# A change to a kernel

A Trainium2 kernel in raw Bass. Each change is traced through the code before it is run; then its result is given, and at the end why.

## The inputs

From the reference program:

~~~python
kernel_name = 'mk_metaformer_d1_conv_nchw1024_r4_c70659'
~~~

The reference program's inputs, by name, type and shape:

~~~text
x: float32 [8, 256, 32, 32]
L0_conv_in_proj_w: float32 [768, 256]
L0_conv_in_proj_b: float32 [768]
L0_conv_dw_w: float32 [256, 1, 3]
L0_conv_dw_b: float32 [256]
L0_conv_dbc_w: float32 [34, 256]
L0_conv_dbc_b: float32 [34]
L0_conv_A_log: float32 [2, 8]
L0_conv_Dparam: float32 [2]
L0_conv_mobius: float32 [2, 4]
L0_conv_out_proj_w: float32 [256, 256]
L0_conv_out_proj_b: float32 [256]
L0_ffn_gate_w: float32 [256, 8]
L0_ffn_gate_b: float32 [8]
L0_ffn_expert_w: float32 [8, 256, 256]
L0_ffn_expert_b: float32 [8, 256]
~~~

## The kernel

This version passes the check below. Parts that the changes do not touch are left out, as marked.

~~~python
import math
from contextlib import ExitStack
import concourse.bass as bass
from concourse import mybir
F32 = mybir.dt.float32
F32R = mybir.dt.float32r
I32 = mybir.dt.int32
U32 = mybir.dt.uint32
ALU = mybir.AluOpType
ACT = mybir.ActivationFunctionType
AX = mybir.AxisListType
P = 128
# ... lines 13 to 18 left out
        self.sem, self.per, self.start = sem, per, start
    def at(self, unit, k):
        return unit * self.per + k + self.start
# ... lines 22 to 28 left out
        self.engine, self.counts, self.unit, self.k = engine, counts, unit, 0
# ... lines 30 to 36 left out
def metaformer(nc, x, in_w, in_b, dw_w, dw_b, dbc_w, dbc_b, a_log, d_par, mobius, out_w, out_b,
               gate_w, gate_b, exp_w, exp_b, out):
    NB, C, H, W = x.shape
    N = H * W
    HEADS, S = a_log.shape
# ... lines 42 to 49 left out
    RW = P + R
# ... lines 51 to 61 left out
    with ExitStack() as ctx:
# ... lines 63 to 94 left out
        before = sb("before", [P, P])
# ... lines 96 to 162 left out
        bank = [ctx.enter_context(nc.psum_tensor(f"bank{i}", [P, 512], F32)) for i in range(8)]
# ... lines 164 to 167 left out
        staged = [[v.rearrange("p a c -> p (a c)").rearrange("p (t c) -> p t c", c=HEADS * RW) for v in xr[0:2]],
# ... lines 169 to 185 left out
        x3h, x3l = ((v[:, :, HALF:2 * HALF],
                     rlf[:, i * KC * HALF:(i + 1) * KC * HALF].rearrange("p (k n) -> p k n", k=KC))
                    for i, v in enumerate((xhl[:, 0], xhl[:, 1])))
# ... lines 189 to 242 left out
        cols_out = signal("cols_out", 1)
        cols_copied = signal("cols_copied", 1)
# ... lines 245 to 248 left out
        w_ready = signal("w_ready", 4)
# ... lines 250 to 289 left out
        r3_full = [signal(f"r3_full{i}", E // 2) for i in range(TPH)]
        r3_free = [signal(f"r3_free{i}", E // 2) for i in range(TPH)]
        y_gated = signal("y_gated", KC)
        z_ready = signal("z_ready", KC)
        zh_ready = signal("zh_ready", KC)
        zl_ready = signal("zl_ready", KC)
        t_ready = signal("t_ready", KC)
        stats3 = signal("stats3", 1)
        std3 = signal("std3", 1)
        xn3_ready = signal("xn3_ready", TPH)
        x3h_ready = signal("x3h_ready", KC)
        soft_in = signal("soft_in", 1)
        soft_exp = signal("soft_exp", 1)
        w3_ready = signal("w3_ready", 1)
        out_stored = signal("out_stored", 16)
        dve3_soft = signal("dve3_soft", 8)
        dve3 = signal("dve3", 2 * TPH + 2)
        dve3_ffn = signal("dve3_ffn", TPH * (E // 2))
        block = ctx.enter_context(nc.Block())
        CHUNKS = NG * NT
        S_BANK, BC_BANK, A_BANK, B_BANK, SY_BANK = 0, 1, 4, 5, 6
        X_BANKS, XN_BANKS, D_BANK, R_BANKS = (0, 1, 4, 5), (4, 5, 0, 1), 7, (6, 4, 5, 6)
        WEXP_PARTS = 4
        FRONT_BANKS = (5, 4)
        def row_bank(b, f):
            return R_BANKS[f] if b + 1 < NB else (6, 6, 7, 6)[f]
        def chunks(body):
            for q in range(CHUNKS):
                body(q)
        def bc(ap, axis, n):
            shape = list(ap.shape)
            shape.insert(axis, n)
            return ap.unsqueeze(axis).broadcast_to(shape)
        def rows_of_all_stored(engine, b):
            for i in range(2):
                engine.wait_ge(rows_stored[i].sem, rows_stored[i].at((b + 1 - i) // 2, 0))
        def part_waits(engine):
            engine.sem_inc(parted, 1)
        def token_rows(dst, i):
            return dst[:, i * GB:(i + 1) * GB, :].rearrange("p b c -> p (b c)")
        def dt_of(c):
            return xr[c.row][:, :, P]
        def split3(hi_lo_w, hi_lo_x):
            return ((hi_lo_w[0], hi_lo_x[0]), (hi_lo_w[0], hi_lo_x[1]), (hi_lo_w[1], hi_lo_x[0]))
        @block.sync
        def _(sync):
            def load_x(b):
                sync.dma_start(xin[:, :, :], x_v[b]).then_inc(xin_ready.sem, 16)
            def transposed(b):
                for i in range(2):
                    sync.wait_ge(x_full[i].sem, x_full[i].at(b, 2))
            sync.dma_start(mob[:, :, :].rearrange("p h q -> p (h q)"),
                           mobius.rearrange("h q -> (h q)").partition_broadcast(P)).then_inc(mob_in, 16)
            load_x(0)
            sync.dma_start(win_raw, in_w.rearrange("(m p) c -> p m c", p=P)).then_inc(win_in, 16)
            sync.dma_start(wout_raw, out_w.rearrange("(m p) c -> p m c", p=P)).then_inc(win_in, 16)
            sync.dma_start(dbcraw[:, :], dbc_w).then_inc(win_in, 16)
            for dst, src in (
                (inb[:, :], in_b.rearrange("(m p) -> p m", p=P)),
                (dww[:, :, :], dw_w.rearrange("(k p) o t -> p k (o t)", p=P)),
                (dwb[:, :], dw_b.rearrange("(k p) -> p k", p=P)),
                (dbcb[:, :, :].rearrange("p h r -> p (h r)"), dbc_b.partition_broadcast(P)),
                (acol[:, :, :].rearrange("p h s -> p (h s)"), a_log.rearrange("h s -> (h s)").partition_broadcast(P)),
                (gateraw[:, :, :], gate_w.rearrange("(k p) e -> p k e", p=P)),
                (expb[:, :], exp_b),
                (outb[:, :], out_b.rearrange("(k p) -> p k", p=P)),
                (gateb[:, :], gate_b.partition_broadcast(P)),
                (dpar[:, :], d_par.partition_broadcast(P)),
            ):
                sync.dma_start(dst, src).then_inc(small_in, 16)
            transposed(0)
            load_x(1)
            def load_experts(j):
                sync.dma_start(wexp_raw[j % 2], exp_w.rearrange("e (k p) d -> p (e k) d", p=P)[:, 4 * j:4 * j + 4, :]).then_inc(
# ... lines 364 to 373 stand in the diff
                sync.wait_ge(rows_split.sem, rows_split.at(c.q, 1))
                sync.wait_ge(bc_loaded.sem, bc_loaded.at(c.q, 0))
                sync.dma_start(bc_d[c.two], r6[:, :, :].bitcast(F32)).then_inc(bc_stored.sem, 16)
                sync.wait_ge(bc_stored.sem, bc_stored.at(c.q, 16))
                if c.q == 1:
                    sync.wait_ge(cr_zero[1], 5)
                part_waits(sync)
                src = bc_d[c.two].rearrange("(s t) r c -> t r s c", t=ST)
                for t in range(ST):
                    sync.dma_start(cr[c.two][6 * t:6 * t + 6, :, t * SUB:(t + 1) * SUB].bitcast(F32),
                                   src[t, :, :, P:P + SUB]).then_inc(bc_loaded.sem, 16)
                sync.dma_start(bl[c.two][0:6 * ST, :, :].bitcast(F32), bc_d[c.two].rearrange("(s t) r c -> t r s c", t=ST)[
                    :, :, :, 0:P]).then_inc(bc_loaded.sem, 16)
            def batch(b):
                if b == NB - 2:
                    for h in range(HEADS):
                        sync.wait_ge(order_stored[h], 16 * NT)
                        sync.dma_start(turn[h * SUB:(h + 1) * SUB, :, :].rearrange("p q i -> p (q i)"),
                                       order_d.rearrange("(h n p) w -> p h n w", h=HEADS, p=SUB)[:, h, :, 0]).then_inc(
                            order_loaded, 16)
                if b + 2 < NB:
                    transposed(b + 1)
                    load_x(b + 2)
                if b == 1:
                    sync.wait_ge(score_ready, 2)
                    sync.dma_start(score_d.rearrange("h (t p) -> p h t", p=P), score[:, :, :]).then_inc(scores_moved, 16)
                    sync.wait_ge(scores_moved, 16)
                    for h in range(HEADS):
                        sync.dma_start(srow[h], score_d[h].partition_broadcast(P)).then_inc(scores_moved, 16)
                if 0 < b < NB - 1:
                    store_rows(b - 1)
                if b in (2, 3):
                    sync.wait_ge(wexp_low, b - 1)
                    load_experts(b)
                for hf in range(2):
                    sync.wait_ge(mm_used[hf].sem, mm_used[hf].at(b, 2 * KC))
                sync.dma_start(rg_d[b, :, 0:KC * N], rg[:, 0:KC, :].rearrange("p k n -> p (k n)")).then_inc(
                    res_stored.sem, 16)
                if b == NB - 1:
                    sync.wait_ge(cr_zero[0], 4)
                    sync.wait_ge(kbd_zero, 3)
                    spread(Chunk(0))
                sync.wait_ge(gate_ready.sem, gate_ready.at(b, KC))
                sync.dma_start(rg_d[b, :, KC * N:2 * KC * N], rg[:, KC:2 * KC, :].rearrange("p k n -> p (k n)")).then_inc(
                    gate_stored.sem, 16)
            for b in range(NB):
                batch(b)
            def store_y(c):
                for h in range(HEADS):
                    sync.wait_ge(y2_used[h].sem, y2_used[h].at(c.q, 1))
                sync.dma_start(y_d[c.q // NT][c.q % NT], ysb[c.two][:, :, :]).then_inc(
                    y_stored[c.two].sem, 16)
            def body(q):
                if q + 1 < CHUNKS:
                    if q:
                        sync.wait_ge(bc_full[1].sem, bc_full[1].at(q - 1, 3))
# ... lines 430 to 437 stand in the diff
                    sync.dma_start(xin[:, :, :], x_v[0]).then_inc(x3_ready.sem, 16)
                if q == CHUNKS - 5:
                    sync.wait_ge(res_stored.sem, res_stored.at(NB, 0))
                    sync.wait_ge(gate_stored.sem, gate_stored.at(NB, 0))
                    sync.wait_ge(rows_stored[1].sem, rows_stored[1].at(NB // 2, 0))
                    sync.dma_start(rg0, rg_d[0].rearrange("p (k n) -> p k n", n=N)[:, :, 0:HALF]).then_inc(rg0_ready, 16)
            chunks(body)
            sync.wait_ge(summed.sem, summed.at(CHUNKS, 0))
            sync.wait_ge(last_product.sem, last_product.at(CHUNKS, 0))
            sync.dma_start(rg[:, :, :].rearrange("p k n -> p (k n)"), rg_d[0]).then_inc(rg3_ready.sem, 16)
            store_y(Chunk(CHUNKS - 1))
            def batch3(b, ahead):
                if ahead:
                    sync.wait_ge(z_ready.sem, z_ready.at(2 * b + 2, 0))
                    sync.dma_start(rg[:, :, :].rearrange("p k n -> p (k n)"), rg_d[b + 1]).then_inc(
                        rg3_ready.sem, 16)
                    sync.wait_ge(t_ready.sem, t_ready.at(2 * b + 2, 0))
                    sync.dma_start(xin[:, :, :], x_v[b + 1]).then_inc(x3_ready.sem, 16)
                for hf in range(2):
                    for k in range(KC):
                        sync.wait_ge(res_free[k].sem, res_free[k].at(2 * b + hf, 1))
                    sync.dma_start(out_v[b, :, :, hf * HALF:(hf + 1) * HALF], osb).then_inc(out_stored.sem, 16)
            with sync.Fori(0, NB - 1) as b:
                batch3(b, True)
            batch3(NB - 1, False)
            sync.wait_ge(out_stored.sem, out_stored.at(2 * NB, 0))
        @block.gpsimd
        def _(pool):
            pool.memset(ident[:, :], 0.0).then_inc(pool_setup, 1)
            pool.memset(root[:, :], -0.5).then_inc(pool_setup, 1)
            pool.memset(euler[:, :], math.e).then_inc(pool_setup, 1)
            pool.memset(minus[:, :], -1.0).then_inc(pool_setup, 1)
            pool.iota(itok[:, :], [[P, NT]], base=0, channel_multiplier=1).then_inc(pool_setup, 1)
            pool.iota(itile[:, :], [[1, NT]], base=0, channel_multiplier=0).then_inc(pool_setup, 1)
            pool.iota(token[:, :, :], [[HEADS, NT], [1, HEADS]], base=0, channel_multiplier=NT * HEADS).then_inc(pool_setup, 1)
            pool.wait_ge(pool_setup, 7)
            pool.affine_select(out=ident[:, :], in_=ident[:, :], compare_op=ALU.not_equal, fill=1.0, base=0,
                               pattern=[[-1, P]], channel_multiplier=1).then_inc(pool_setup, 1)
            for m in (cumu, cuml, before):
                pool.memset(m[:, :], 1.0).then_inc(pool_setup, 1)
            pool.memset(same[:, :], 0.0).then_inc(pool_setup, 1)
            pool.memset(bwx[:, :], 0.0).then_inc(pool_setup, 1)
            pool.memset(cw[:, :], 0.0).then_inc(pool_setup, 1)
            pool.memset(r6[:, :, :].bitcast(F32), 0.0).then_inc(pool_setup, 1)
            def deviations(b):
                pool.wait_ge(stats_done.sem, stats_done.at(b, 1))
                pool.tensor_tensor(rstd[:, :], mv[:, :, 1], root[:, :], ALU.pow).then_inc(rstd_done.sem, 1)
            deviations(0)
            pool.wait_ge(pool_setup, 15)
            pool.affine_select(out=cumu[:, :], in_=cumu[:, :], compare_op=ALU.is_ge, fill=0.0, base=0,
                               pattern=[[1, P]], channel_multiplier=-1).then_inc(pool_setup, 1)
            for m in (cuml, before):
                pool.affine_select(out=m[:, :], in_=m[:, :], compare_op=ALU.is_ge, fill=0.0, base=-1,
                                   pattern=[[-1, P]], channel_multiplier=1).then_inc(pool_setup, 1)
            pool.wait_ge(pool_setup, 18)
            pool.memset(same[0:SUB, 0:SUB], 1.0).then_inc(pool_setup, 1)
            pool.wait_ge(pool_setup, 19)
            pool.memset(same[SUB:P, SUB:P], 1.0).then_inc(pool_setup, 1)
            pool.wait_ge(pool_setup, 20)
            pool.affine_select(out=cumu[:, SUB:P], in_=cumu[:, SUB:P], compare_op=ALU.is_ge, fill=0.0,
                               base=-SUB, pattern=[[0, SUB]], channel_multiplier=1).then_inc(pool_setup, 1)
            pool.affine_select(out=cuml[:, 0:SUB], in_=cuml[:, 0:SUB], compare_op=ALU.is_ge, fill=0.0,
                               base=SUB - 1, pattern=[[0, SUB]], channel_multiplier=-1).then_inc(pool_setup, 1)
            pool.wait_ge(weights_t, 6)
            pool.memset(ssm[:, :, 0:1], 0.0).then_inc(pads_done, 1)
            pool.memset(ssm[:, :, N + 1:N + 2], 0.0).then_inc(pads_done, 1)
            TERMS = 7
            def softplus_power(b):
                own = Steps(pool, soft_front, b)
                pool.wait_ge(neg_ready.sem, neg_ready.at(b, 2))
                own.did(pool.tensor_tensor(sp[:, 1, :], euler[:, :], sp[:, 0, :], ALU.pow))
                own.settle()
                own.did(pool.tensor_scalar(sp[:, 2, :], sp[:, 1, :], 2.0, None, ALU.add))
                own.settle()
                return own
# ... lines 513 to 540 left out
            def steps_and_rows(b):
                half = TPH * HEADS
                for hf, v in enumerate(staged[b % 2]):
# ... lines 544 to 546 left out
                for hf, v in enumerate(staged[b % 2]):
# ... lines 548 to 702 left out
        def _(act):
# ... lines 704 to 739 left out
            def stage_rows(b, lo, hi):
                act.wait_ge(rows_stored[b % 2].sem, rows_stored[b % 2].at(b // 2, 0))
                for f in range(lo, hi):
                    act.wait_ge(rows_full.sem, rows_full.at(b, f + 1))
                    act.activation(staged[b % 2][f // 2][:, 2 * (f % 2):2 * (f % 2) + 2, :].rearrange("p t (h c) -> p (t h) c", h=HEADS)[:, :, 0:P],
# ... lines 745 to 767 left out
            def columns(c):
                act.wait_ge(cols_out.sem, cols_out.at(c.q, 1))
                act.activation(cwt[c.four][:, :], bank[A_BANK][:, 0:P], ACT.Copy).then_inc(cols_copied.sem, 1)
            def store_rows(b):
                act.wait_ge(rows_ready.sem, rows_ready.at(b, 4))
                act.wait_ge(rows_staged.sem, rows_staged.at(b, 4))
                for hf, v in enumerate(staged[b % 2]):
                    act.dma_start(rows_d[b // GB][:, hf * TPH * HEADS:(hf + 1) * TPH * HEADS, b % GB, :],
                                  v.rearrange("p t (h c) -> p (t h) c", h=HEADS)).then_inc(rows_stored[b % 2].sem, 16)
            def batch(b):
# ... lines 778 to 792 left out
                if not ahead:
# ... lines 794 to 796 left out
                    store_rows(b - 1)
# ... lines 798 to 851 left out
            def body(q):
# ... lines 853 to 862 left out
                columns(c)
# ... lines 864 to 903 left out
            def last_chunks():
# ... lines 905 to 908 left out
                columns(c)
# ... lines 910 to 915 left out
                columns(last)
# ... lines 917 to 949 left out
        def _(pe):
# ... lines 951 to 990 left out
            def in_proj(b, par, lo, hi, halves=(0, 1)):
                for m in range(lo, hi):
                    for hf in halves:
# ... lines 994 to 996 left out
                                pe.wait_ge(xl_ready[k].sem, xl_ready[k].at(b, hf + 1))
                        pe.wait_ge(mm_used[hf].sem, mm_used[hf].at(b, m))
                        for n, (w, v) in enumerate(split3(win, (xb[par][:, 0], xb[par][:, 1]))):
                            for k in range(KC):
                                last = pe.matmul(bank[2 + hf][:, :], w[:, k, m * P:(m + 1) * P], v[:, k, cols],
                                                 start=(n + k == 0), stop=(n + k == 3))
                        last.then_inc(mm_full[hf].sem, 1)
            def dbc_by_tokens(b, lo=0, hi=NT):
                if lo == 0:
                    pe.wait_ge(xf_ready.sem, xf_ready.at(b, KC))
                    pe.wait_ge(dbc_used.sem, dbc_used.at(b, 0))
                for t in range(lo, hi):
                    for k in range(KC):
                        last = pe.matmul(bank[D_BANK][:, t * HEADS * R:(t + 1) * HEADS * R], xf[:, k, t * P:(t + 1) * P],
                                         wdbc[:, k, :], start=(k == 0), stop=(k == KC - 1))
                if hi == NT:
                    last.then_inc(dbc_full.sem, 1)
            def rows_by_tokens(b, lo, hi):
                for f in range(lo, hi):
                    if f in (0, 3):
                        pe.wait_ge(rows_staged.sem, rows_staged.at(b, 0 if f == 0 else (1 if b + 1 < NB else 2)))
                    elif b + 1 < NB:
                        pe.wait_ge(xl_ready[f - 1].sem, xl_ready[f - 1].at(b + 1, 1))
                    elif f == 1:
                        pe.wait_ge(rows_staged.sem, rows_staged.at(b, 1))
                    else:
                        pe.wait_ge(dbc_used.sem, dbc_used.at(b, 3))
                    for i in range(2):
                        t = 2 * f + i
                        for h in range(HEADS):
                            last = pe.transpose(bank[row_bank(b, f)][:, (HEADS * i + h) * P:(HEADS * i + h + 1) * P],
                                                xf[:, h, t * P:(t + 1) * P], ident[:, :])
                    last.then_inc(rows_full.sem, 1)
            def sums_of(c):
                pe.wait_ge(xr_ready[c.row].sem, xr_ready[c.row].at(c.turn4, 32))
                pe.wait_ge(args_ready.sem, args_ready.at(c.q, 0))
                if c.q:
                    pe.wait_ge(w_ready.sem, w_ready.at(c.q - 1, 4))
                if c.q > 1:
                    pe.wait_ge(h_ready.sem, h_ready.at(c.q - 2, 2))
                pe.matmul(bank[S_BANK][:, 0:ST], cumu[:, :], dt_of(c), start=True, stop=True)
                pe.matmul(bank[S_BANK][:, ST:2 * ST], cuml[:, :], dt_of(c), start=True, stop=True).then_inc(
                    s_full.sem, 1)
            def rows_of(c):
                pe.wait_ge(bt_ready.sem, bt_ready.at(c.q, 1))
                pe.wait_ge(args_ready.sem, args_ready.at(c.q, 1))
                if c.q:
                    pe.wait_ge(rows_split.sem, rows_split.at(c.q, 0))
                    pe.wait_ge(dec_ready.sem, dec_ready.at(c.q, 0))
                if c.q > 1:
                    pe.wait_ge(cols_copied.sem, cols_copied.at(c.q - 1, 0))
                part_waits(pe)
                for i in range(2):
                    pe.transpose(bank[A_BANK][0:S * ST, i * P:(i + 1) * P], bct[:, i].rearrange("p s t -> p (s t)"),
                                 ident[:, :])
                pe.matmul(bank[A_BANK][:, 2 * P:2 * P + 1], args[:, 0, :, :].rearrange("p t c -> p (t c)"), ends[:, :],
                          start=True, stop=True).then_inc(rows_out.sem, 1)
            def times_of(c):
                pe.wait_ge(dtri_ready.sem, dtri_ready.at(c.q, 1))
                pe.wait_ge(dist_set.sem, dist_set.at(c.q, 0))
                pe.matmul(bank[B_BANK][:, :], same[:, :], dtri[:, :, :].rearrange("p s n -> p (s n)"),
                          start=True, stop=False)
                pe.matmul(bank[B_BANK][:, :], identr[:, :], bigr[:, :, :].rearrange("p s n -> p (s n)"),
                          start=False, stop=True).then_inc(b_full.sem, 1)
            def states(c):
                pe.wait_ge(w_ready.sem, w_ready.at(c.q, 4))
                if c.q + 1 < CHUNKS:
                    pe.wait_ge(args_ready.sem, args_ready.at(c.q + 1, 1))
                for g in range(4):
                    rows = slice(PART * g, PART * (g + 1))
                    for e in range(2):
                        last = pe.matmul(bank[S_BANK][rows, 3 * P:4 * P], bwx[:, e * P + PART * g:e * P + PART * (g + 1)],
                                         xr[c.row][:, 2 * g + e, 0:P], start=(e == 0), stop=(e == 1))
                last.then_inc(st_full.sem, 1)
            def columns(c):
                if c.q + 1 < CHUNKS:
                    pe.wait_ge(rows_split.sem, rows_split.at(c.q + 1, 1))
                    pe.wait_ge(dec_ready.sem, dec_ready.at(c.q + 1, 1))
                pe.wait_ge(w_ready.sem, w_ready.at(c.q, 4))
                pe.transpose(bank[A_BANK][:, 0:P], cw[:, :], ident[:, :]).then_inc(cols_out.sem, 1)
            def batch(b):
                par, ahead = b % 2, b + 1 < NB
                if b == 0:
                    in_proj(b, par, 0, 1)
                if ahead:
                    x_by_tokens(b + 1)
                if ahead:
                    in_proj(b, par, 1, 5)
                    normalised_x(b + 1)
                    in_proj(b, par, 5, MI, (0,))
                    dbc_by_tokens(b, 0, TPH)
                    in_proj(b, par, 5, MI, (1,))
                    dbc_by_tokens(b, TPH, NT)
                    rows_by_tokens(b, 0, 2)
                    in_proj(b + 1, 1 - par, 0, 1, (0,))
                    rows_by_tokens(b, 2, 4)
                    in_proj(b + 1, 1 - par, 0, 1, (1,))
                else:
                    in_proj(b, par, 1, 3)
                    pe.wait_ge(consts_ready, 1)
                    pe.wait_ge(rows_staged.sem, rows_staged.at(b - 1, 4))
                    sums_of(Chunk(0))
                    in_proj(b, par, 3, 4)
                    rows_of(Chunk(0))
                    times_of(Chunk(0))
                    in_proj(b, par, 4, 5)
                    dbc_by_tokens(b)
                    in_proj(b, par, 5, MI)
                    sums_of(Chunk(1))
                    rows_of(Chunk(1))
                    states(Chunk(0))
            pe.wait_ge(pool_setup, 8)
            x_by_tokens(0)
            weights()
            pe.wait_ge(weights_split, 1)
            normalised_x(0)
            pe.wait_ge(weights_split, 2)
            for b in range(NB):
                batch(b)
            def products(c, lo, hi):
                for s in range(lo, hi):
                    if s == 0:
                        pe.wait_ge(bc_loaded.sem, bc_loaded.at(c.q + 1, 0))
                        if c.q == 0:
                            pe.wait_ge(dskip_ready, 4)
                    if c.q == 0 and s in (1, 2):
                        pe.wait_ge(mm_used[s - 1].sem, mm_used[s - 1].at(NB, 0))
                    if s == 1:
                        pe.wait_ge(k_ready.sem, k_ready.at(c.q, 0))
                    pe.wait_ge(bc_used[s % 3].sem, bc_used[s % 3].at(c.q, s // 3))
                    pe.matmul(bank[BC_BANK + s % 3][:, :], bl[c.two][:, s, :], cr[c.two][:, s, :], start=True,
                              stop=True).then_inc(bc_full[s % 3].sem, 1)
            def y_states(c, i):
                pe.wait_ge(hx_ready.sem, hx_ready.at(c.q, 1))
                pe.wait_ge(y2_used[i].sem, y2_used[i].at(c.q, 0))
                pe.matmul(bank[SY_BANK + i][:, :], cwt[c.four][:, :],
                          hx[c.two][:, GB * i:GB * (i + 1), :].rearrange("p t c -> p (t c)"),
                          start=True, stop=False, skip_group_check=True)
            def y_kernel(c, i):
                pe.wait_ge(k_ready.sem, k_ready.at(c.q, 2))
                for b in range(GB):
                    last = pe.matmul(bank[SY_BANK + i][:, b * P:(b + 1) * P], kbd[:, GB * i + b, :],
                                     xr[c.row][:, GB * i + b, 0:P],
                                     start=False, stop=(b == GB - 1), skip_group_check=True)
                last.then_inc(y2_full[i].sem, 1)
            def y_of(c, i):
                y_states(c, i)
                y_kernel(c, i)
# ... lines 1145 to 1155 stand in the diff
                    out_proj(0, FRONT_BANKS)
                if q:
                    y_of(Chunk(q - 1), 0)
                else:
                    rows_by_tokens(NB - 1, 0, 1)
                products(c, 4, 6)
                if q == CHUNKS - 2:
                    first_y_by_channels(1)
                if q:
                    y_of(Chunk(q - 1), 1)
                else:
                    rows_by_tokens(NB - 1, 1, 4)
                if q + 2 < CHUNKS:
                    sums_of(Chunk(q + 2))
                products(c, 6, S)
                if q + 2 < CHUNKS:
                    rows_of(Chunk(q + 2))
                if q + 1 < CHUNKS:
                    states(Chunk(q + 1))
            def transpose_tiles(dst, src):
                for i in range(TPH):
                    last = pe.transpose(dst[:, i * P:(i + 1) * P], src(i), ident[:, :])
                return last
            def first_y_by_channels(k):
                if k == 0:
                    pe.wait_ge(gathered[0].sem, gathered[0].at(1, 0))
                    pe.wait_ge(dist_set.sem, dist_set.at(CHUNKS, 0))
                else:
                    pe.wait_ge(y_gated.sem, y_gated.at(0, 1))
                transpose_tiles(bank[FRONT_BANKS[0]], lambda i: y0[:, i // 2, i % 2, k * P:(k + 1) * P]).then_inc(
                    y_full[k].sem, 1)
            def y_by_channels(b, hf):
                pe.wait_ge(gathered[hf].sem, gathered[hf].at(b + 1, 0))
                for k in range(KC):
                    pe.wait_ge(m3_free[k].sem, m3_free[k].at(2 * b + hf - 1, 2))
                    transpose_tiles(bank[2 + k], lambda i: xtm[:, TPH * hf + i, k * P:(k + 1) * P]).then_inc(
                        y_full[k].sem, 1)
            def out_proj(v, banks=(2, 3)):
                pe.wait_ge(zl_ready.sem, zl_ready.at(v, KC))
                if banks == FRONT_BANKS:
                    pe.wait_ge(cols_copied.sem, cols_copied.at(CHUNKS, 0))
                for m in range(KC):
                    pe.wait_ge(m3_free[m].sem, m3_free[m].at(v, 0))
                    for n, (w, x_) in enumerate(split3(wout, (zh, zl))):
                        for k in range(KC):
                            last = pe.matmul(bank[banks[m]][:, :], w[:, k, m * P:(m + 1) * P], x_[:, k, :],
                                             start=(n + k == 0), stop=(n + k == 3))
                    last.then_inc(m3_full[m].sem, 1)
            def t_by_tokens(v, banks=(0, 1)):
                pe.wait_ge(t_ready.sem, t_ready.at(v, KC))
                for f in range(2):
                    pe.wait_ge(y_gated.sem, y_gated.at(v, f + 1))
                    pe.wait_ge(bias_added[f].sem, bias_added[f].at(v, 0))
                    for i in range(2):
                        t = 2 * f + i
                        for k in range(KC):
                            last = pe.transpose(bank[banks[f]][:, (KC * i + k) * P:(KC * i + k + 1) * P],
                                                tcm[:, k, t * P:(t + 1) * P], ident[:, :])
                    last.then_inc(t_full[f].sem, 1)
            def normalised_by_channels(v, xn=xn3, banks=(0, 1)):
                pe.wait_ge(xn3_ready.sem, xn3_ready.at(v, TPH))
                for k in range(KC):
                    pe.wait_ge(t_copied[k].sem, t_copied[k].at(v, 1))
                    transpose_tiles(bank[banks[k]], lambda i: xn[:, i, k * P:(k + 1) * P]).then_inc(xn_full[k].sem, 1)
            def logits(v, par):
                for k in range(KC):
                    pe.wait_ge(x3l_ready[k].sem, x3l_ready[k].at(v, 1))
                pe.wait_ge(m3_free[0].sem, m3_free[0].at(v, 1))
                for n, (w, x_) in enumerate(split3(wgate, (x3h[par], x3l[par]))):
                    for k in range(KC):
                        last = pe.matmul(bank[2][0:E, :], w[:, k, :], x_[:, k, :], start=(n + k == 0),
                                         stop=(n + k == 3))
                last.then_inc(m3_full[0].sem, 1)
            def logits_by_tokens(v):
                pe.wait_ge(m3_free[0].sem, m3_free[0].at(v, 2))
# ... lines 1231 to 1250 left out
            def experts(v, par, lo, hi):
                for n8 in range(lo, hi):
                    ep, i = divmod(n8, TPH)
                    pe.wait_ge(r3_free[i].sem, r3_free[i].at(v, ep))
                    for n, (w, x_) in enumerate(split3(wexp, (x3h[par], x3l[par]))):
# ... lines 1256 to 1313 left out
        def _(dve):
# ... lines 1315 to 1451 left out
            def dbc_in(b):
# ... lines 1453 to 1458 left out
                for hf, v in enumerate(staged[b % 2]):
# ... lines 1460 to 1554 left out
                dve.tensor_copy(bct[:, :, :, :].rearrange("p v s t -> p t v s"),
                                xr[c.row][:, :, P + 1:RW].rearrange("p t (v s) -> p t v s", v=2)).then_inc(bt_ready.sem, 1)
            def exponents(c):
                dve.wait_ge(s_full.sem, s_full.at(c.q, 1))
                dve.wait_ge(dist_set.sem, dist_set.at(c.q, 0))
                sums = bank[S_BANK][:, 0:2 * ST]
                dve.tensor_copy(cs[:, :, :].rearrange("p i t -> p (i t)"), sums).then_inc(s_free.sem, 1)
                dve.wait_ge(exp_args.sem, exp_args.at(c.q, 0))
                if c.q:
                    dve.wait_ge(rows_out.sem, rows_out.at(c.q, 0))
                dve.tensor_tensor(args[:, :, :, :], bc(sums.rearrange("p (i t) -> p i t", i=2), 3, HEADS * S),
                                  bc(bc(acol[:, :, :].rearrange("p h s -> p (h s)"), 1, ST), 1, 2),
                                  ALU.mult).then_inc(args_ready.sem, 1)
            def distances(c):
                d = dist[c.two][:, :, :]
                dve.wait_ge(b_full.sem, b_full.at(c.q, 1))
                dve.wait_ge(s_free.sem, s_free.at(c.q, 1))
                dve.tensor_tensor(d, bank[B_BANK][:, :].rearrange("p (t n) -> p t n", n=SUB),
                                  bc(cs[:, 0, :], 2, SUB), ALU.subtract).then_inc(dist_set.sem, 1)
            def rows_low(c):
                dve.wait_ge(rows_hi.sem, rows_hi.at(c.q, 4))
                src = bank[A_BANK][0:S * ST, :]
                for dst, hi, part in ((r6[:, 2, 0:SUB], r6[:, 0, 0:SUB], src[:, 0:SUB]),
                                      (r6[:, 5, SUB:P], r6[:, 3, SUB:P], src[:, SUB:P]),
                                      (r6[:, 1, P:P + SUB], r6[:, 0, P:P + SUB], src[:, P:P + SUB])):
                    dve.tensor_tensor(dst, part, hi.bitcast(F32), ALU.subtract).then_inc(r6_steps.sem, 1)
                dve.wait_ge(r6_steps.sem, r6_steps.at(c.q, 3))
                dve.tensor_tensor(r6[:, 4, P:P + SUB], src[:, P + SUB:2 * P], r6[:, 3, P:P + SUB].bitcast(F32),
                                  ALU.subtract).then_inc(rows_split.sem, 1)
            def weigh(c):
                dve.wait_ge(exp_args.sem, exp_args.at(c.q, 1))
                if c.q:
                    dve.wait_ge(st_full.sem, st_full.at(c.q - 1, 1))
                    dve.wait_ge(cols_out.sem, cols_out.at(c.q, 0))
                by_pairs = bwx[:, :].rearrange("p (e k) -> p e k", e=2)[:, :, 0:P].rearrange("p e (g x) -> p e g x", x=PART)
                by_tiles = cw[:, :].rearrange("p (t x) -> p t x", x=HEADS * S)
                for h in range(HEADS):
                    rr, own_cols = slice(SUB * h, SUB * h + SUB), slice(h * S, (h + 1) * S)
                    dve.tensor_tensor(by_pairs[rr, :, :, own_cols],
                                      xr[c.row][rr, :, P + 1:P + 1 + S].rearrange("p (g e) s -> p e g s", e=2),
                                      argx[rr, 1, :, own_cols].rearrange("p (g e) s -> p e g s", e=2),
                                      ALU.mult).then_inc(w_ready.sem, 1)
                    dve.tensor_tensor(by_tiles[rr, :, own_cols], xr[c.row][rr, :, P + 1 + S:RW],
                                      argx[rr, 0, :, own_cols], ALU.mult).then_inc(w_ready.sem, 1)
            def next_states(c):
                dve.wait_ge(dec_ready.sem, dec_ready.at(c.q, 1))
                dve.wait_ge(st_full.sem, st_full.at(c.q, 1))
                now, then, add = hs[c.four], hs[(c.four + 1) % 4], bank[S_BANK][:, 3 * P:4 * P]
                dve.scalar_tensor_tensor(now[SUB:P, :], now[0:SUB, :], dec[0:SUB, c.two:c.two + 1], add[0:SUB, :],
                                         ALU.mult, ALU.add).then_inc(h_ready.sem, 1)
                dve.wait_ge(h_ready.sem, h_ready.at(c.q, 1))
                if c.q % NT == NT - 1:
                    dve.memset(then[0:SUB, :], 0.0).then_inc(h_ready.sem, 1)
                else:
                    dve.scalar_tensor_tensor(then[0:SUB, :], now[SUB:P, :], dec[SUB:P, c.two:c.two + 1], add[SUB:P, :],
                                             ALU.mult, ALU.add).then_inc(h_ready.sem, 1)
            def times_decay(c, s):
                dve.wait_ge(e_ready.sem, e_ready.at(c.q, s + 1))
                dve.wait_ge(bc_full[s % 3].sem, bc_full[s % 3].at(c.q, s // 3 + 1))
                if s < S - 1:
                    dve.tensor_tensor(ee[:, s, :], ee[:, s, :], bank[BC_BANK + s % 3][:, :], ALU.mult).then_inc(
                        bc_used[s % 3].sem, 1)
                else:
                    dve.tensor_tensor(bank[BC_BANK + s % 3][:, :], ee[:, s, :], bank[BC_BANK + s % 3][:, :],
                                      ALU.mult).then_inc(last_product.sem, 1)
            def whole_kernel(c):
                dve.wait_ge(summed.sem, summed.at(c.q, S - 2))
                dve.wait_ge(last_product.sem, last_product.at(c.q, 1))
                if c.q:
                    for i in range(2):
                        dve.wait_ge(y2_full[i].sem, y2_full[i].at(c.q - 1, 1))
                for i in range(2):
                    rr = slice(SUB * i, SUB * i + SUB)
                    dve.tensor_tensor(kbd[rr, :, rr], ksum[c.two][rr, :].rearrange("p (s n) -> p s n", s=ST),
                                      bank[BC_BANK + 1][rr, :].rearrange("p (s n) -> p s n", s=ST),
# ... lines 1630 to 1638 stand in the diff
                    low_z(0)
                if q + 1 < CHUNKS:
                    distances(Chunk(q + 1))
                times_decay(c, 1)
                times_decay(c, 2)
                times_decay(c, 3)
                if q + 1 < CHUNKS:
                    weigh(Chunk(q + 1))
                times_decay(c, 4)
                if q == CHUNKS - 2:
                    first_gate(0)
                times_decay(c, 5)
                if q == CHUNKS - 2:
                    first_gate(1)
                if q + 2 < CHUNKS:
                    flatten(Chunk(q + 2))
                    exponents(Chunk(q + 2))
                if q == CHUNKS - 1:
                    first_residual()
                times_decay(c, 6)
                times_decay(c, 7)
                if q + 1 < CHUNKS:
                    next_states(Chunk(q + 1))
            eps_t = 1e-5
            def next_rows(b):
                dve.wait_ge(idx3_ready.sem, idx3_ready.at(b, 1))
                dve.tensor_scalar(batch_no[:, :], batch_no[:, :], 1.0, None, ALU.add).then_inc(idx3_step.sem, 1)
                dve.wait_ge(idx3_step.sem, idx3_step.at(b, 1))
                dve.tensor_scalar(jump[:, :], batch_no[:, :], float(GB), float(-GB), ALU.is_equal,
                                  ALU.mult).then_inc(idx3_step.sem, 1)
                dve.wait_ge(idx3_step.sem, idx3_step.at(b, 2))
                dve.tensor_scalar(idxf[:, :, :], idxf[:, :, :], jump[:, :], 1.0, ALU.add, ALU.add).then_inc(
                    idx3_step.sem, 1)
                dve.wait_ge(idx3_step.sem, idx3_step.at(b, 3))
                for hf in range(2):
                    dve.wait_ge(gathered[hf].sem, gathered[hf].at(b + 1, 0))
                dve.tensor_copy(idxu[:, :, :], idxf[:, :, :]).then_inc(idx3_ready.sem, 1)
            def gate_y(b, hf):
                v = 2 * b + hf
                dve.wait_ge(rg3_ready.sem, rg3_ready.at(b, 16))
                dve.wait_ge(zl_ready.sem, zl_ready.at(v, 0))
                for k in range(KC):
                    dve.wait_ge(y_full[k].sem, y_full[k].at(v, 1))
                    dve.tensor_tensor(z[:, k, :], bank[2 + k][:, :], rg[:, KC + k, hf * HALF:(hf + 1) * HALF],
                                      ALU.mult).then_inc(y_gated.sem, 1)
            def low_z(v):
                for k in range(KC):
                    dve.wait_ge(zh_ready.sem, zh_ready.at(v, k + 1))
                    dve.tensor_tensor(zl[:, k, :], z[:, k, :], zh[:, k, :].bitcast(F32),
                                      ALU.subtract).then_inc(zl_ready.sem, 1)
            def residual(b, hf):
                v = 2 * b + hf
                dve.wait_ge(x3_ready.sem, x3_ready.at(b, 16))
                for k in range(KC):
                    dve.wait_ge(m3_free[k].sem, m3_free[k].at(v, 1))
                    dve.tensor_tensor(tcm[:, k, :], tcm[:, k, :], xin[:, k, hf * HALF:(hf + 1) * HALF],
                                      ALU.add).then_inc(t_ready.sem, 1)
            def first_residual():
                dve.wait_ge(x3_ready.sem, x3_ready.at(0, 16))
                for k in range(KC):
                    dve.wait_ge(m3_free[k].sem, m3_free[k].at(0, 1))
                    dve.tensor_tensor(tcm[:, k, :], bank[FRONT_BANKS[k]][:, :], xin[:, k, 0:HALF], ALU.add).then_inc(
                        t_ready.sem, 1)
            def statistics3(own, v, par):
                for i in range(TPH):
                    dve.wait_ge(t_copied[i // 2].sem, t_copied[i // 2].at(v, 1))
                    own.did(dve.bn_stats(bst[:, i, :], ttm[par][:, i, :]))
                own.settle()
                part_waits(dve)
                for i in range(TPH):
                    own.did(dve.bn_aggr(mv[:, i, :], bst[:, i, :]))
                own.settle()
                dve.tensor_scalar(mv[:, 0:TPH, 1], mv[:, 0:TPH, 1], eps_t, None, ALU.add).then_inc(stats3.sem, 1)
            def normalise(own, v, par, xn=xn3):
                dve.wait_ge(std3.sem, std3.at(v, 1))
# ... lines 1714 to 1766 left out
            def add_experts(v, par, pair):
# ... lines 1768 to 1777 left out
                for n, (ep, i) in enumerate(units):
# ... lines 1779 to 1881 left out
~~~

## The check

Each version is built for the chip and then run in the instruction-level simulator with its race detector on. The run must end, and the outputs must be finite and agree with the reference within bounds. A version can fail by a data race, a semaphore race, a deadlock, NaN or inf, wrong values, a read of memory that it has not written, or a refusal by the build. The simulator fills memory that was never written with NaN and refuses most reads of bytes that still belong to an earlier tile. The race detector takes semaphore waits and drains, with what follows from them, as order. Queue order serves between TensorE's matmuls and transposes, except in the row-tile case below; on another engine it does not order a compute instruction's write after an earlier compute instruction's read, whatever the distance. It also counts as data races, when nothing orders them, two engines on one PSUM bank and 32-partition quadrant, reads included; two matmuls from different row tiles of one tiling mode into one bank and quadrant; and two Pool instructions in which different Q7 cores both read or both write the same 16 partitions, the cores being counted from each operand's start partition. A wait on an engine's compute instruction covers its earlier compute instructions. Most reads of SBUF or PSUM bytes last written under another tensor's name are refused, padding included.

## Change 1, to the kernel above

~~~diff
--- before.py
+++ after.py
@@ -364,10 +364,11 @@
                     wexp_in, 16)
             for j in range(2):
                 load_experts(j)
-            def store_rows(b):
+            def store_rows(b, halves=(0, 1)):
                 sync.wait_ge(rows_ready.sem, rows_ready.at(b, 4))
                 sync.wait_ge(rows_staged.sem, rows_staged.at(b, 4))
-                for hf, v in enumerate(staged[b % 2]):
+                for hf in halves:
+                    v = staged[b % 2][hf]
                     sync.dma_start(rows_d[b // GB][:, hf * TPH * HEADS:(hf + 1) * TPH * HEADS, b % GB, :],
                                    v.rearrange("p t (h c) -> p (t h) c", h=HEADS)).then_inc(rows_stored[b % 2].sem, 16)
             def spread(c):
@@ -430,8 +431,8 @@
                     spread(Chunk(q + 1))
                 if q:
                     store_y(Chunk(q - 1))
-                if q == 3:
-                    store_rows(NB - 1)
+                if q in (3, 4):
+                    store_rows(NB - 1, (q - 3,))
                 if q == CHUNKS - 2:
                     for h in range(HEADS):
                         sync.wait_ge(y2_full[h].sem, y2_full[h].at(q - 2, 1))
@@ -1145,11 +1146,10 @@
             def body(q):
                 c = Chunk(q)
                 products(c, 0, 1)
+                columns(c)
                 if q + 1 < CHUNKS:
                     times_of(Chunk(q + 1))
-                products(c, 1, 3)
-                columns(c)
-                products(c, 3, 4)
+                products(c, 1, 4)
                 if q == CHUNKS - 2:
                     first_y_by_channels(0)
                 if q == CHUNKS - 1:
@@ -1630,9 +1630,9 @@
                                       ALU.add).then_inc(k_ready.sem, 1)
             def body(q):
                 c = Chunk(q)
-                times_decay(c, 0)
                 if q + 1 < CHUNKS:
                     rows_low(Chunk(q + 1))
+                times_decay(c, 0)
                 if q:
                     whole_kernel(Chunk(q - 1))
                 if q == CHUNKS - 1:
~~~

### Trace

1. Hunks in diff order.
   - Sync `store_rows` gains `halves`; its waits and the 16 per DMA on `rows_stored[b % 2]` stay.
   - Sync `body`: the two halves of batch NB-1 are stored at q = 3 and q = 4, formerly both at q = 3.
   - PE `body`: `columns(c)` (bank 4, `cols_out`) moves ahead of `times_of(q+1)` (bank 5) and of products 1 and 2 (banks 2 and 3).
   - DVE `body`: `rows_low(q+1)` (bank 4, `r6`) moves ahead of `times_decay(c, 0)` (bank 1, `ee`).

2. Store halves. `halves=(q - 3,)` gives (0,) at q=3 and (1,) at q=4, so `v = staged[b % 2][hf]` covers both exactly once. The default keeps both for earlier calls. The unit total stays 32. `rows_of_all_stored` waits for whole units, and the `rg0` load waits `rows_stored[1].at(NB // 2, 0)` at CHUNKS-5. A partial count of 16 cannot satisfy either, and no new writer feeds the semaphore.

3. Could the later half stall a gather that sync itself needs? At q=4 sync first performs `spread(5)` and `store_y(3)`. The latter needs `y_of(3)`, issued in PE body 4. A gather of the next group must wait for all rows. The pool lines that issue it are left out, as is the number of `xr` buffers. `turn4` and `c.four` suggest four-deep reuse, under which chunk q+4 replaces data whose last PE read is `y_kernel(c, i)` in body q+1. No printed line makes body 4 need that gather.

4. PE columns, q=0. After product 0, it waits for `rows_split.at(1, 1)`, `dec_ready.at(1, 1)` and `w_ready.at(0, 4)`. `rows_of(Chunk(1))` has already run in the last batch, so `rows_out` for chunk 1 does not depend on body 0. DVE body 0 now begins with `rows_low(1)`, which of the other engines waits only for ACT's `rows_hi.at(1, 4)`. The old PE order with the new DVE order is not what is present: both moved together, and `rows_split` does not sit behind product 1.

5. Middle trip, q=5. PE needs `rows_split(6)` from the first DVE action of body 5. Its `rows_out` came from `rows_of(6)` in PE body 4. `w_ready.at(5,4)` comes from `weigh(5)` in DVE body 4. Product 1 then needs `k_ready.at(5,0)`, supplied by `whole_kernel(4)`; that waits for `y2_full` of chunk 3, issued in PE body 4. No cycle appears there. `distances(6)` follows on DVE and meets the `times_of(6)` that PE issues after columns.

6. Could ACT need `times_of(q+1)` or product 1 before giving `rows_hi` or `dec_ready` for q+1? DVE already ran `rows_low(q+1)` before `distances(q+1)`, so `rows_hi` cannot need `dist_set(q+1)`. ACT lines 853 to 862 are left out, so the place of `dec_ready` cannot be confirmed. `next_states` needs it only at the end.

7. Bank 4 overwrite. `columns` writes columns 0:128 after both `rows_split(q+1)` and `dec_ready(q+1)`, closing its DVE and ACT readers. The preceding ACT copy was covered by `rows_of(q+1)` waiting `cols_copied.at(c.q - 1, 0)`. The next `rows_of(q+2)` waits for the copy of chunk q. For `cwt[c.four]`, the old reader `y_states(q-4)` was issued in body q-3. The PSUM page says matmuls complete in program order, so ACT's `cols_out` wait covers it.

8. DVE `r6`. The old leading `times_decay` implied product 0 and `bc_loaded(q)`, hence the earlier store. Does removing that order expose the DMA reading `r6`? ACT writes the high pieces of the same stored tensor before `rows_hi.at(c.q, 4)`, so that writer needs the store finished too, and DVE inherits its order. ACT's own wait is in left-out lines.

9. Bank 4 readers. A DVE read beside ACT's decay read of column 256 would collide under the PSUM page's bank rule. `rows_hi` orders the four high pieces; whether it also covers the decay read depends on omitted ACT lines. The dropped prior wait on `e_ready` could matter only if decay follows `rows_hi` without its own wait. Printed code does not establish that.

10. Last trips. At CHUNKS-2, `first_y_by_channels(0)` still waits `dist_set.at(CHUNKS, 0)` before using bank 5. At CHUNKS-1, columns skips the q+1 waits, while `out_proj` waits `cols_copied.at(CHUNKS, 0)` before bank 4. Both remain closed.

11. No printed line yields a failure. The riskiest new access is `rows_low` reading bank 4 early, ordered by `rows_hi.at(c.q, 4)`; its relation to the decay read is the residual doubt. The forecast is a pass.

Verdict before the run: it passes the check (chance of passing: 76 in 100).

### Result

The version failed with a data race.

~~~text
PsumBankConflict: PSUM bank conflict (core 0): PE WRITE(bank4) and the earlier Activation READ(bank4) both use PSUM bank 4, partitions 0-31, and nothing orders them: the earlier instruction is Activation instruction #730 and engine PE is only synchronized with Activation instructions through #728.
Prior Instruction I-3505 : ACT Activation wait:S[cols_out]>=16 out=[dt.float32@cwt2_set:[[128, 128], [1, 128]]] in=[dt.float32@bank4_set:[[512, 128], [1, 128]], 0, 1, 0] func=ActivationFunctionType.Copy  update:S[cols_copied]++1
Current Instruction I-6153 :  PE Matmult wait:S[w_ready]>=65 out=[dt.float32@bank4_set:[[512, 128], [1, 128]]] in=[dt.float32@ident_set:[[128, 128], [1, 128]], dt.float32@cw_set:[[128, 128], [1, 128]]] start_tensor_calc=True stop_tensor_calc=True is_transpose=True tile_size=(128, 128) tile_position=(0, 0)  update:S[cols_out]++1
~~~

## Trying a fix

The PE write is the transpose in `columns`, waiting `w_ready` >= 65; the earlier ACT read is the `cwt` copy, waiting `cols_out` >= 16. With a start value of 1 for both signals (likely, as those lines are left out), these are chunk 15's transpose and chunk 14's copy, with CHUNKS 16. Earlier trips get copy order from `rows_of(Chunk(q + 2))`: in body q it waits for chunk q's copy. Body CHUNKS-2 has no such call, and `columns(CHUNKS-1)` skips both q+1 waits. Its `w_ready` wait follows only the previous PE transpose through `weigh`. Products 1 and 2 formerly preceded it and likely brought the copy's order; moving `columns(c)` ahead removed that. The last transpose needs `cols_copied` for the preceding chunk. An `else` in `columns` supplies it and keeps the new order.

~~~diff
--- before.py
+++ after.py
@@ -1074,4 +1074,6 @@
                     pe.wait_ge(rows_split.sem, rows_split.at(c.q + 1, 1))
                     pe.wait_ge(dec_ready.sem, dec_ready.at(c.q + 1, 1))
+                else:
+                    pe.wait_ge(cols_copied.sem, cols_copied.at(c.q, 0))
                 pe.wait_ge(w_ready.sem, w_ready.at(c.q, 4))
                 pe.transpose(bank[A_BANK][:, 0:P], cw[:, :], ident[:, :]).then_inc(cols_out.sem, 1)
~~~

For the last chunk, `cols_copied.at(c.q, 0)` counts the copy of chunk CHUNKS-2, so the bank 4 read precedes the write. That copy needs a transpose already issued in the preceding PE body. The old order likely had the copy finished before product 2, so a deadlock is unlikely. No count or space changes, and the last copy cannot advance the semaphore before this wait. Left-out ACT lines and faults later in the run remain the risk. Chance of passing: 88 in 100.

The patched version passed the check.

The pass confirms that waiting for `cols_copied` before the last transpose removes the conflict and that the run still ends; the patched version was not run on a chip. It cures the fault, keeps every move of the change, and gives up only the overlap of that transpose with the preceding copy. "follows only the previous PE transpose" is too narrow: `weigh` also waits for `exp_args` and `st_full`.

## Why change 1 failed

The deciding rule is in the check and the Trainium skill's PSUM page: a TensorE write and a ScalarE read of one bank and quadrant need an order. Before the change, product 1's `k_ready` wait stood behind DVE's `times_decay(c, 0)` and its `e_ready` wait on ACT, likely the cover; the ACT lines that would place the copy before that signal are left out. A chip is exposed too: a collision, or `cwt` filled with the next chunk's columns.

The trace in hindsight. Step 10 went wrong: "At CHUNKS-1, columns skips the q+1 waits ... Both remain closed." It noted the skipped waits and then checked only `out_proj`, never the previous copy.

Step 7 assumed a cover for all trips: "The preceding ACT copy was covered by `rows_of(q+1)` waiting `cols_copied.at(c.q - 1, 0)`." That holds for q from 1 to CHUNKS-2. For q = CHUNKS-1 it would need `rows_of(Chunk(CHUNKS))`, which `if q + 2 < CHUNKS` rules out. Listing what PE waits for between `columns(Chunk(CHUNKS-2))` and `columns(Chunk(CHUNKS-1))` would have shown no `cols_copied`, and no other wait that the printed lines tie to the copy. Step 4 tested the move only for deadlock and only at q=0.

Step 11's "No printed line yields a failure" falls with these. Its doubt about `rows_low` and the decay read is not what the message names, and the patched version passed with that read still early.

To carry over. When an instruction that rewrites a PSUM bank is moved ahead of waits in a pipelined loop, name the wait that covers the previous reader on the last trip as well, where guards such as `if q + 2 < CHUNKS` drop the prefetch step that carried it.
